# A change to a kernel

A Trainium2 kernel in raw Bass. Each change is traced through the code before it is run; then its result is given, and at the end why.

## The inputs

From the reference program:

~~~python
kernel_name = 'mk_gnn_preln_d2_gnn_r8_a7d9f8'
~~~

The reference program's inputs, by name, type and shape:

~~~text
x: float32 [12500, 32]
src: int32 [400000]
dst: int32 [400000]
edge_attr_16: float32 [400000, 16]
edge_weight: float32 [400000]
L0_gnn_W_bond: float32 [16, 1024]
L0_gnn_b_bond: float32 [1024]
L0_gnn_W_ih: float32 [96, 32]
L0_gnn_W_hh: float32 [96, 32]
L0_gnn_b_ih: float32 [96]
L0_gnn_b_hh: float32 [96]
~~~

## The kernel

This version passes the check below. Parts that the changes do not touch are left out, as marked.

~~~python
from contextlib import ExitStack
import concourse.bass as bass
from concourse import mybir
F32 = mybir.dt.float32
BF16 = mybir.dt.bfloat16
I32 = mybir.dt.int32
ALU = mybir.AluOpType
ACT = mybir.ActivationFunctionType
AX = mybir.AxisListType
P = 128
STEPS = 4
CH = 2
NQ = 4
QP = P // NQ
CPT = QP // CH
J1 = 25
JG = 5
J2 = 16
J3 = 16
GI = 2
TU = 4
RB = 4
GB = 7
JD = 8
BIG = 1 << 23
EPS = 1e-5
W_ONE, W_DST, W_WEIGHT, W_POS_D, W_LO_D, W3 = 16, 17, 18, 19, 20, 21
K1 = 17
MW = 49
def up(a, b):
    return -(-a // b) * b
class Chain:
    def __init__(self, engine, sem, base=0):
        self.engine, self.sem, self.base, self.n = engine, sem, base, 0
    def __call__(self, instruction):
        instruction.then_inc(self.sem, 1)
        self.n += 1
        self.engine.wait_ge(self.sem, self.base + self.n)
def pairs(engine, total, body):
    with engine.Fori(0, total // 2) as i:
        body(i * 2, 0, i)
        body(i * 2 + 1, 1, i)
    if total % 2:
        body(total - 1, 0, total // 2)
def pairs_after_first(engine, total, body):
    body(0, 0, 0, True)
    if total > 2:
        with engine.Fori(0, (total - 1) // 2) as i:
            body(i * 2 + 1, 1, i, False)
            body(i * 2 + 2, 0, i + 1, False)
    if total % 2 == 0:
        body(total - 1, 1, total // 2 - 1, False)
def gnn_program(nc, x, src, dst, attr, weight, w_bond, b_bond, w_ih, w_hh, b_ih, b_hh, out):
    N, D = x.shape
    E = src.shape[0]
    KA = attr.shape[1]
    assert D == 32 and KA == 16 and E % (P * J1) == 0
    HB = up(N, P) // P
    HG = up(HB, GB)
    NG = HG // GB
    T1 = E // P
    IT1 = T1 // J1
    RUN = J2 // 4
    T2 = up(T1 + RUN * HB, 2 * J2)
    NRUN = T2 // RUN
    IT2 = T2 // J2
    assert IT2 % 2 == 0
    T3 = up(-(-(E + N * (CH - 1)) // P), GI * J3)
    IT3 = T3 // J3
    QS = T3 * QP
    QC = QS // CH
    NCH = NQ * QC
    FULL = N // P
    REST = N - FULL * P
    NT = J3 * CPT
    NGR = IT3 // GI
    GW = GI * NT
    CT = GW // TU
    HT = NT // CT
    USES = ((NGR + 1) // 2, NGR // 2)
    CS = NGR - 2
    KI = up(STEPS * CS * JD, J1) // J1
    assert STEPS * CS * JD >= T1 and KI > IT1
    assert T3 * P < BIG and T2 * P < BIG and HB <= P and HB * D <= 7 * 512 and NGR % 2 == 1 and NRUN % 4 == 0
    assert RB == 2 * GI and GI * HT == TU and CT <= P and GW <= 512
    r3 = nc.dram_tensor("edges_by_node", [T3 * P, W3], F32).ap()
    m2_all = nc.dram_tensor("messages_by_bucket", [T2 * P + RB * P * J3, MW], F32).ap()
    m2 = m2_all[0:T2 * P]
    st = nc.dram_tensor("chunk_sums", [NCH, D], F32).ap()
    ht = nc.dram_tensor("h_table", [HG * P, D], F32).ap()
    gx = nc.dram_tensor("g_by_chunk", [NCH, D], F32).ap()
    gs = nc.dram_tensor("g_of_every_chunk", [NCH, D], F32).ap()
    flags = nc.dram_tensor("carry_flags", [NCH, 1], F32).ap()
    keys_d = nc.dram_tensor("source_keys", [E], F32).ap()
    lo_d_s = nc.dram_tensor("source_low_keys", [E], BF16).ap()
    outer = ExitStack()
    with outer:
# ... lines 98 to 133 left out
        def hold(engine):
            engine.sem_inc(s_seen, 1)
# ... lines 136 to 140 left out
        with ExitStack() as sort:
# ... lines 142 to 418 left out
            s_sc = [sem(f"rows_scattered{b}") for b in range(2)]
# ... lines 420 to 439 left out
            with ExitStack() as c3:
# ... lines 441 to 488 left out
                def _(sp):
                    def low_keys(it, b):
                        sp.wait_ge(s_ot, it * NS + NS)
                        hold(sp)
# ... lines 493 to 498 left out
                    def load(it, b, i):
# ... lines 500 to 502 left out
                        hold(sp)
                        sp.dma_start(key_row[b][:], keys_d[e].unsqueeze(0).broadcast_to([P, EI])).then_inc(s_kr[b], 16)
                        sp.wait_ge(s_row, it + 1)
                        hold(sp)
# ... lines 507 to 522 left out
                def _(pe):
# ... lines 524 to 527 left out
                    def body(it, b, i, first):
                        for s in range(NS):
# ... lines 530 to 536 left out
                            else:
                                pe.wait_ge(s_bxr, t)
                                was = at - S if s or b else 2 * J1 - S
                                hold(pe)
# ... lines 541 to 548 left out
                            for k, (j0, j1) in enumerate(BATCHES):
                                pe.wait_ge(s_nf, t * NB3 + k + 1)
                                hold(pe)
# ... lines 552 to 555 left out
                                if k == 0:
                                    pe.wait_ge(s_lr, t + 1)
                                    hold(pe)
# ... lines 559 to 564 left out
                def _(act):
# ... lines 566 to 587 left out
                    def make_row(it, b, i):
                        act.wait_ge(s_ld[b], i * 48 + 48)
                        act.wait_ge(s_sc[b], i * (16 * J1))
# ... lines 591 to 608 left out
                def _(dve):
# ... lines 610 to 664 left out
                    def place_m2_b(ch, b):
                        pos = row[b][:, :, W_POS_D].bitcast(I32)
                        ch(dve.tensor_scalar(pos, si[:], P - 1, L2, ALU.bitwise_and, ALU.logical_shift_left))
                        ch(dve.tensor_tensor(ti[:], ti[:], pos, ALU.bitwise_or))
                        ch(dve.tensor_scalar(si[:], si[:], 7 + L2, 7 + L2, ALU.logical_shift_right, ALU.logical_shift_left))
                        dve.tensor_tensor(pos, si[:], ti[:], ALU.bitwise_or).then_inc(s_place, 1)
                    stages = (place_r3_a, place_r3_b, place_r3_c, place_m2_a, place_m2_b)
                    def place_stage(n, ch, it, b, i):
                        if n == 0:
                            dve.wait_ge(s_lk, it * NS + NS)
                            dve.wait_ge(s_bp, it * NS + NS)
                            dve.wait_ge(s_rp, it * NS + 3 * NS)
                            dve.wait_ge(s_sc[b], i * (16 * J1))
                            dve.wait_ge(s_place, it + 2)
                        stages[n](ch, b)
                    take_keys(0, 0)
                    for n in (1, 2, 3):
                        builds[n](0, 0)
                    def body(it, b, i, first):
                        ch = Chain(dve, s_v3, (it - 1) * KP + base) if not first else None
                        by_tile = key_row[b][:].rearrange("l (u p) -> l u p", u=J1)
                        for s in range(NS):
                            t = it * NS + s
                            tiles = slice(s * S, (s + 1) * S)
                            dve.wait_ge(s_bx, t + 1)
                            if s == 0:
                                dve.wait_ge(s_obd, it + 1)
                            dve.wait_ge(s_bp, t)
                            dve.tensor_tensor(prod_b[:], bank(nextb), o_bd[:, b * J1 + s * S:b * J1 + s * S + S, :], ALU.mult).then_inc(s_bxr, 1)
                            if s == 0:
                                dve.wait_ge(s_kr[b], i * 16 + 16)
                                dve.wait_ge(s_kf, it + 1)
                            dve.wait_ge(s_rp, t + 2 * NS)
                            for j0, j1 in BATCHES:
                                for j in range(j0, j1):
                                    u, m = s * S + j, j - j0 + 1
                                    last = dve.scalar_tensor_tensor(out=junk[j][:, 0:m, :], in0=by_tile[:, u - m + 1:u + 1, :], scalar=key_f[b][:, u:u + 1],
                                                                    in1=pcon[:, 3 - m:3, :], op0=ALU.is_equal, op1=ALU.mult,
                                                                    accum_out=rep_[b][:, u:u + 1])
                            last.then_inc(s_rp, 1)
                            dve.wait_ge(s_bxr, t + 1)
                            dve.tensor_reduce(bpos[b][:, tiles], prod_b[:], AX.X, ALU.add).then_inc(s_bp, 1)
                            if s < len(builds):
                                builds[s](it + 1, 1 - b)
                            dve.wait_ge(s_look, t + 1)
                            if s == 0:
                                dve.wait_ge(s_oh, it * 2 + 2)
                            dve.wait_ge(s_lk, t)
                            dve.tensor_tensor(prod_l[:], bank(plook[(b + s) % 2]), o_hi[b][:, tiles, :], ALU.mult).then_inc(s_lr, 1)
                            if not first:
                                place_stage(s, ch, it - 1, 1 - b, i + b - 1)
                            dve.wait_ge(s_lr, t + 3)
                            dve.tensor_reduce(look[b][:, tiles], prod_l[:], AX.X, ALU.add).then_inc(s_lk, 1)
                        assert first or ch.n == KP, ch.n
                    pairs_after_first(dve, IT1, body)
                    last = IT1 - 1
                    ch = Chain(dve, s_v3, last * KP + base)
                    for n in range(len(stages)):
                        place_stage(n, ch, last, last % 2, last // 2)
                @block.gpsimd
                def _(pool):
                    def clear_flags(columns):
                        for h in columns:
                            pool.indirect_dma_start(
                                out=flags, out_offset=bass.IndirectOffsetOnAxis(ap=flag_at[:, h:h + 1], axis=0),
                                in_=zrow[:], in_offset=None, bounds_check=NCH - 1, oob_is_err=False).then_inc(s_flag, 16)
                    clear_flags(range(HB // 2))
                    def scatter(it, b, i):
                        pool.wait_ge(s_row, it + 3)
# ... lines 734 to 739 stand in the diff
                    pairs(pool, IT1, scatter)
                    pool.wait_ge(s_sc[0], 16 * J1 * ((IT1 + 1) // 2))
                    pool.wait_ge(s_sc[1], 16 * J1 * (IT1 // 2))
        lay = ExitStack()
        with lay:
            sb, _ = alloc(lay)
            cat = sb("agg_h_one", [P, HG, 2 * D + 2])
            wb = sb("w_bond_blocks", [P, K1, P])
            wx = sb("w_gru", [2 * D + 2, 4 * D])
            mask4 = sb("chunk_of_row", [P, CPT])
            mean = sb("mean", [P, HG])
            var = sb("var", [P, HG])
            dis = sb("deg_inv_sqrt", [P, HG])
            s_x = sem("x_loaded")
            s_xz = sem("x_cleared")
            s_w = sem("weights_loaded")
            s_wz = sem("weights_cleared")
            s_sq = sem("sqrt_wanted")
            s_sqd = sem("sqrt_done")
            s_h0 = sem("h0_stored")
            s_ln = [0]
            def norm_relu(dve, ch, xin, xout, tmp, c=slice(0, HG)):
                wide = [P, c.stop - c.start, D]
                m, v = mean[:, c], var[:, c]
                ch(dve.tensor_reduce(m, xin, AX.X, ALU.add))
                ch(dve.tensor_scalar(m, m, 1.0 / D, None, ALU.mult))
                ch(dve.tensor_tensor(tmp, xin, m.unsqueeze(2).broadcast_to(wide), ALU.subtract))
                ch(dve.tensor_tensor(xout, tmp, tmp, ALU.mult))
                ch(dve.tensor_reduce(v, xout, AX.X, ALU.add))
                ch(dve.tensor_scalar(v, v, 1.0 / D, EPS, ALU.mult, ALU.add))
                dve.sem_inc(s_sq, 1)
                s_ln[0] += 1
                dve.wait_ge(s_sqd, s_ln[0])
                ch(dve.reciprocal(m, v))
                ch(dve.tensor_tensor(tmp, tmp, m.unsqueeze(2).broadcast_to(wide), ALU.mult))
                ch(dve.tensor_scalar(xout, tmp, 0.0, None, ALU.max))
            def node_rows(table, rows):
                return table[0:rows].rearrange("(h l) d -> l h d", l=P)
            with ExitStack() as c6:
                sb, pb = alloc(c6)
                wl = sb("w_bond_rows", [P, K1, D])
                wlt = sb("w_bond_cols", [P, K1, D])
                wg = sb("w_gru_rows", [2 * D, 3, D])
                wgt = sb("w_gru_cols", [2 * D, 3, D])
                xs = sb("x_nodes", [P, HG, D])
                tmp = sb("ln_tmp", [P, HG, D])
                pn = sb("pn", [P, 1])
                pni = sb("pni", [P, 1], I32)
                block = c6.enter_context(nc.Block())
                @block.sync
                def _(sp):
                    sp.wait_ge(s_xz, 1)
                    n = 1
                    sp.dma_start(xs[:, 0:FULL, :], node_rows(x, FULL * P)).then_inc(s_x, 16)
                    if REST:
                        sp.dma_start(xs[0:REST, FULL, :], x[FULL * P:N, :]).then_inc(s_x, 16)
                        n = 2
                    sp.wait_ge(s_wz, 1)
                    for q in range(NQ):
                        rows = wl[q * D:(q + 1) * D]
                        sp.dma_start(rows[:, 0:KA, :], w_bond.rearrange("k (i j) -> i k j", j=D)).then_inc(s_w, 16)
                        sp.dma_start(rows[:, KA, :], b_bond.rearrange("(i j) -> i j", j=D)).then_inc(s_w, 16)
                    sp.dma_start(wg[0:D], w_ih.rearrange("(b g) j -> g b j", g=D)).then_inc(s_w, 16)
                    sp.dma_start(wg[D:2 * D], w_hh.rearrange("(b g) j -> g b j", g=D)).then_inc(s_w, 16)
                    sp.dma_start(wx[2 * D:2 * D + 1, 0:3 * D], b_ih.rearrange("(a g) -> a g", a=1)).then_inc(s_w, 16)
                    sp.dma_start(wx[2 * D + 1:2 * D + 2, 0:2 * D], b_hh[0:2 * D].rearrange("(a g) -> a g", a=1)).then_inc(s_w, 16)
                    sp.dma_start(wx[2 * D + 1:2 * D + 2, 3 * D:4 * D], b_hh[2 * D:3 * D].rearrange("(a g) -> a g", a=1)).then_inc(s_w, 16)
                    sp.wait_ge(s_xz, 2)
                    sp.dma_start(node_rows(ht, HG * P), cat[:, :, D:2 * D]).then_inc(s_h0, 16)
                    sp.wait_ge(s_h0, 16)
                @block.gpsimd
                def _(pool):
                    for h in range(HB // 2, HB):
                        pool.indirect_dma_start(
                            out=flags, out_offset=bass.IndirectOffsetOnAxis(ap=flag_at[:, h:h + 1], axis=0),
                            in_=zrow[:], in_offset=None, bounds_check=NCH - 1, oob_is_err=False).then_inc(s_flag, 16)
                    pool.wait_ge(s_flag, 16 * HB)
                @block.scalar
                def _(act):
                    act.wait_ge(s_sq, 1)
                    act.sqrt(var[:], var[:]).then_inc(s_sqd, 1)
                @block.vector
                def _(dve):
                    ch = Chain(dve, s_cv, steps_v[0])
                    ch(dve.memset(xs[:, FULL:HG, :], 0.0)) if FULL < HG else None
                    dve.sem_inc(s_xz, 1)
                    ch(dve.memset(wx[:], 0.0))
                    dve.sem_inc(s_wz, 1)
                    ch(dve.memset(wb[:], 0.0))
                    ch(dve.memset(cat[:], 1.0))
                    ch(dve.tensor_copy(pni[:], part_f[:]))
                    ch(dve.tensor_scalar(pni[:], pni[:], QP - 1, CH.bit_length() - 1, ALU.bitwise_and, ALU.logical_shift_right))
                    ch(dve.tensor_copy(pn[:], pni[:]))
                    ch(dve.tensor_scalar(mask4[:], iota1_f[:, 0:CPT], -1.0, pn[:, 0:1], ALU.add, ALU.is_equal))
                    dve.wait_ge(s_x, 16 * (2 if REST else 1))
                    norm_relu(dve, ch, xs[:], cat[:, :, D:2 * D], tmp[:])
                    dve.sem_inc(s_xz, 1)
                    dve.wait_ge(s_w, 16 * (2 * NQ + 5))
                    ch(dve.transpose(wlt[:].rearrange("p k j -> p (k j)"), wl[:].rearrange("p k j -> p (k j)")))
                    for q in range(NQ):
                        a = q * D
                        ch(dve.tensor_copy(wb[a:a + D, :, a:a + D], wlt[a:a + D]))
                    ch(dve.transpose(wgt[:].rearrange("p k j -> p (k j)"), wg[:].rearrange("p k j -> p (k j)")))
                    ch(dve.tensor_copy(wx[0:D, 0:3 * D], wgt[0:D].rearrange("p k j -> p (k j)")))
                    ch(dve.tensor_copy(wx[D:2 * D, 0:2 * D], wgt[D:2 * D, 0:2].rearrange("p k j -> p (k j)")))
                    ch(dve.tensor_copy(wx[D:2 * D, 3 * D:4 * D], wgt[D:2 * D, 2]))
                    steps_v[0] += ch.n
            s_rec = [sem(f"rec3_loaded{j}") for j in range(RB)]
            s_hg = [sem(f"h_gathered{j}") for j in range(RB)]
            s_fl = [sem(f"carry_flags_loaded{b}") for b in range(2)]
            s_a = sem("a_made")
            s_hb = sem("h_spread")
            s_t = sem("outer_in_psum")
            s_ts = sem("outer_copied")
            s_msg = sem("messages")
            s_scan = sem("scanned")
            s_tr = sem("scan_transposed")
            s_sc = sem("scan_copied")
            s_st = [sem(f"scan_stored{b}") for b in range(2)]
            s_cr = sem("carries_loaded")
            s_g = [sem(f"sums_gathered{g}") for g in range(NG)]
            s_agg = sem("aggregated")
            s_catt = sem("cat_transposed")
            s_ct = sem("cat_t_copied")
            s_gate = sem("gates_in_psum")
            s_sig = sem("sigmoid_done")
            s_pre = sem("pre_tanh")
            s_tanh = sem("tanh_done")
            s_new = sem("h_new")
            s_hw = sem("h_stored")
            s_v6 = sem("step_chain")
            s_do = sem("dst_onehots_of_group")
            s_dc = sem("dst_of_group_counted")
            s_dd = sem("degrees_added")
            s_dk = sem("dst_keys_in_psum")
            rows3 = r3.rearrange("(i p u) w -> i p (u w)", p=P, u=J3)
            st_rows = st.rearrange("(q i c) d -> i c q d", q=NQ, c=CT)
            flag_rows = flags.rearrange("(q g c) w -> g (w q) c", q=NQ, c=GW)
            GPB = 2
# ... lines 879 to 885 stand in the diff
                rec = [sb(f"rec3_{j}", [P, J3, W3]) for j in range(RB)]
                hb = [sb(f"h_rows{j}", [P, J3, D]) for j in range(RB)]
                hq = [sb(f"h_by_quarter{b}", [P, J3, NQ, D]) for b in range(2)]
                am = [sb(f"a_masked{b}", [P, J3, K1, CPT]) for b in range(2)]
                ts = [sb(f"outer_sums{b}", [P, K1, GW]) for b in range(2)]
                fl = [sb(f"carry_flags{b}", [P, GW]) for b in range(2)]
                sc = [sb(f"scan{b}", [P, GW]) for b in range(2)]
                sct = [sb(f"scan_t{b}", [P, TU, P]) for b in range(2)]
                cr = sb("carries", [P, NQ - 1, D])
                tail = hq[0][:].rearrange("p u q d -> p (u q d)")
                ends = [0]
                for width in (GB * D, GB * P, GB * 2 * D, GB * D, GB * D):
                    ends.append(ends[-1] + width)
                assert ends[-1] <= J3 * NQ * D
                crt, ct, rz, tn, tw = [tail[:, a:z].rearrange("p (h d) -> p h d", h=GB) for a, z in zip(ends, ends[1:])]
                ct = ct[0:2 * D + 2]
                sums = ts[0][:].rearrange("p k c -> p (k c)")[:, 0:HG * D].rearrange("p (h d) -> p h d", d=D)
                pt = [pb(f"outer{k}", [P, GPB, 512]) for k in range(RING)]
                pm = pb("msg_psum", [P, 512])
                px = pb("scan_t_psum", [P, TU, P])
                pg = pb("gates", [P, 8, P])
                mask_ps = pg[:, GB, 0:CPT]
                quarter_ps = pg[:, GB, CPT:CPT + NQ]
                dst_ps = pg[:, GB, CPT + NQ:CPT + NQ + 2 * JD]
                o_dl = sb("dst_low_onehots", [P, JD, P], BF16)
                o_dh = sb("dst_bucket_onehots", [P, JD, HB], BF16)
                lo_all = lo_d[:].rearrange("p i u -> p (i u)")
                hi_all = hi_d[:].rearrange("p i u -> p (i u)")
                block = c7.enter_context(nc.Block())
                def nsteps(eng, body):
                    with eng.Fori(0, STEPS) as s:
                        body(s)
                def groups_of_step(eng, s, body):
                    body(s * IT3, s * NGR, 0, 0, 0, 0)
                    body(s * IT3 + GI, s * NGR + 1, 1, 0, 1, 1)
                    with eng.Fori(1, NGR // 2) as i:
                        body(s * IT3 + i * (2 * GI), s * NGR + i * 2, 0, i, i * 2, 2)
                        body(s * IT3 + i * (2 * GI) + GI, s * NGR + i * 2 + 1, 1, i, i * 2 + 1, 2)
                    body(s * IT3 + (NGR - 1) * GI, s * NGR + NGR - 1, 0, NGR // 2, NGR - 1, 2)
                @block.sync
                def _(sp):
                    def step(s):
                        def group(n0, ng, b, i, g, past):
                            for j in range(GI):
                                sp.wait_ge(s_a, n0 + j + 1)
                                sp.wait_ge(s_hb, n0 + j + 1)
                                sp.dma_start(rec[b * GI + j][:], rows3[bass.ds(g * GI + j, 1)].rearrange("a p w -> (a p) w")).then_inc(s_rec[b * GI + j], 16)
                            sp.wait_ge(s_scan, ng + 1)
                            sp.dma_start(fl[b][:], flag_rows[bass.ds(g, 1)].rearrange("a q c -> (a q) c")
                                         .unsqueeze(1).broadcast_to([NQ, QP, GW])).then_inc(s_fl[b], 16)
                        groups_of_step(sp, s, group)
                        for b in range(2):
                            sp.wait_ge(s_st[b], s * (16 * TU * USES[b]) + 16 * TU * USES[b])
                        for q in range(NQ - 1):
                            sp.dma_start(cr[:, q, :], st[QC * (q + 1) - 1:QC * (q + 1), :].broadcast_to([P, D])).then_inc(s_cr, 16)
                        for g in range(NG):
                            sp.wait_ge(s_new, s * NG + g + 1)
                            sp.dma_start(ht[g * GB * P:(g + 1) * GB * P].rearrange("(h l) d -> l h d", l=P),
                                         cat[:, g * GB:(g + 1) * GB, D:2 * D]).then_inc(s_hw, 16)
                        sp.wait_ge(s_hw, s * (16 * NG) + 16 * NG)
                        hold(sp)
                    nsteps(sp, step)
                @block.gpsimd
                def _(pool):
                    def step(s):
                        pool.wait_ge(s_hw, s * (16 * NG))
                        hold(pool)
                        def group(n0, ng, b, i, g, past):
                            for j in range(GI):
                                r = b * GI + j
                                pool.wait_ge(s_rec[r], (s * USES[b] + i) * 16 + 16)
# ... lines 957 to 964 stand in the diff
                                        in_offset=bass.IndirectOffsetOnAxis(ap=rec[r][:, u, W_DST:W_DST + 1].bitcast(I32), axis=0)
                                    ).then_inc(s_hg[r], 16)
                        groups_of_step(pool, s, group)
                        for b in range(2):
                            pool.wait_ge(s_st[b], s * (16 * TU * USES[b]) + 16 * TU * USES[b])
                        hold(pool)
                        for g in range(NG):
                            for h in range(g * GB, (g + 1) * GB):
                                pool.indirect_dma_start(
                                    out=sums[:, h, :], out_offset=None, in_=st,
                                    in_offset=bass.IndirectOffsetOnAxis(ap=last_chunk[:, h:h + 1], axis=0)).then_inc(s_g[g], 16)
                    nsteps(pool, step)
                @block.vector
                def _(dve):
                    K = 2 * (NQ - 1) * NG + 3 * NG
                    V0 = 5 + NQ
                    dve.memset(sc[1][:], 0.0).then_inc(s_v6, 1)
                    dve.tensor_copy(mask_ps, mask4[:]).then_inc(s_v6, 1)
                    dve.memset(quarter_ps, 0.0).then_inc(s_v6, 1)
                    dve.memset(node_d[:], 0.0).then_inc(s_v6, 1)
                    dve.wait_ge(s_v6, 4)
                    for q in range(NQ):
                        dve.memset(pg[q * QP:(q + 1) * QP, GB, CPT + q:CPT + q + 1], 1.0).then_inc(s_v6, 1)
                    dve.wait_ge(s_v6, V0 - 1)
                    dve.sem_inc(s_do, 1)
                    dve.sem_inc(s_dd, 1)
                    dve.sem_inc(s_a, RB)
                    dve.sem_inc(s_hb, RB)
                    dve.sem_inc(s_scan, 2)
                    def step(s):
                        def make_a(n, b, i, j):
                            r = b * GI + j
                            dve.wait_ge(s_rec[r], (s * USES[b] + i) * 16 + 16)
                            dve.wait_ge(s_t, n * NB + NB)
                            dve.tensor_tensor(am[j][:], rec[r][:, :, 0:K1].unsqueeze(3).broadcast_to([P, J3, K1, CPT]),
                                              mask_ps.unsqueeze(1).unsqueeze(1).broadcast_to([P, J3, K1, CPT]),
                                              ALU.mult).then_inc(s_a, 1)
                        def spread_h(n, b, i, j):
                            r = b * GI + j
                            dve.wait_ge(s_hg[r], (s * USES[b] + i) * (16 * J3) + 16 * J3)
                            dve.wait_ge(s_t, n * NB + NB)
                            dve.tensor_tensor(hq[j][:], hb[r][:].unsqueeze(2).broadcast_to([P, J3, NQ, D]),
                                              quarter_ps.unsqueeze(1).unsqueeze(3).broadcast_to([P, J3, NQ, D]),
                                              ALU.mult).then_inc(s_hb, 1)
                        def scan(ng, b, uses):
                            dve.wait_ge(s_msg, ng + 3)
                            dve.wait_ge(s_fl[b], uses * 16 + 16)
                            dve.wait_ge(s_scan, ng + 2)
                            dve.wait_ge(s_tr, ng + 1)
                            dve.tensor_tensor_scan(sc[b][:], fl[b][:], pm[:, 0:GW],
                                                   sc[1 - b][:, GW - 1:GW], ALU.mult, ALU.add).then_inc(s_scan, 1)
                        def take_dst(g):
                            tiles = bass.ds(s * (CS * JD) + (g - 2) * JD, JD)
                            dve.wait_ge(s_do, s * CS + g - 1)
                            dve.tensor_copy(dst_ps[:, 0:JD], lo_all[:, tiles])
                            dve.tensor_copy(dst_ps[:, JD:2 * JD], hi_all[:, tiles]).then_inc(s_dk, 1)
                        def onehots_of_dst(g):
                            dve.wait_ge(s_dk, s * CS + g - 1)
                            dve.wait_ge(s_dc, s * CS + g - 1)
                            dve.tensor_tensor(o_dl[:], iota_b[:].unsqueeze(1).broadcast_to([P, JD, P]),
                                              dst_ps[:, 0:JD].unsqueeze(2).broadcast_to([P, JD, P]), ALU.is_equal)
                            dve.tensor_tensor(o_dh[:], iota_b[:, 0:HB].unsqueeze(1).broadcast_to([P, JD, HB]),
                                              dst_ps[:, JD:2 * JD].unsqueeze(2).broadcast_to([P, JD, HB]), ALU.is_equal).then_inc(s_do, 1)
                        def add_degrees(g):
                            dve.wait_ge(s_dc, s * CS + g)
                            dve.wait_ge(s_dd, s * CS + g - 1)
                            dve.tensor_tensor(node_d[:, 0:HB], node_d[:, 0:HB], px[:, 0, 0:HB], ALU.add).then_inc(s_dd, 1)
                        def group(n0, ng, b, i, g, past, last=False):
                            if past == 2:
                                scan(ng - 2, b, s * USES[b] + i - 1)
                                take_dst(g)
                            spread_h(n0, b, i, 0)
                            make_a(n0 + 1, b, i, 1)
                            if past == 2:
                                onehots_of_dst(g)
                                add_degrees(g)
                            spread_h(n0 + 1, b, i, 1)
                            if b == 0 and not last:
                                make_a(n0 + GI, 1, i, 0)
# ... lines 1044 to 1052 left out
                        scan(s * NGR + NGR - 2, 1, s * USES[1] + USES[1] - 1)
                        scan(s * NGR + NGR - 1, 0, s * USES[0] + USES[0] - 1)
# ... lines 1055 to 1092 left out
                def _(pe):
                    pe.sem_inc(s_dc, 1)
                    pe.sem_inc(s_t, 2 * NB)
                    pe.sem_inc(s_msg, 2)
                    pe.sem_inc(s_tr, 2)
                    def step(s):
# ... lines 1099 to 1106 left out
                        def count_dst(ng, g_):
                            pe.wait_ge(s_do, s * CS + g_)
                            pe.wait_ge(s_sc, ng + 1)
                            hold(pe)
# ... lines 1111 to 1113 left out
                        def turn_scan(ng, b):
                            pe.wait_ge(s_scan, ng + 3)
                            pe.wait_ge(s_sc, ng + 1)
                            hold(pe)
# ... lines 1118 to 1120 left out
                        def group(n0, ng, b, i, g_, past):
                            for j in range(GI):
                                pe.wait_ge(s_a, n0 + (j + RB + 1))
                                pe.wait_ge(s_hb, n0 + (j + RB + 1))
                                for g in range(NB):
                                    if g == NB // 2 and j == 1 and past == 2:
                                        pe.wait_ge(s_dd, s * CS + g_)
                                        turn_scan(ng - 2, b)
                                    if g == NB - 2 and j == 0 and past == 2:
                                        count_dst(ng - 2, g_)
                                    pe.wait_ge(s_ts, n0 * NB + (j * NB + g + 1))
                                    for u in range(GPB):
                                        last = pe.matmul(pt[g % RING][:, u, 0:KC], hq[j][:, g * GPB + u, :, :].rearrange("p q d -> p (q d)"),
                                                         am[j][:, g * GPB + u, :, :].rearrange("p k c -> p (k c)"), start=True, stop=True)
                                    last.then_inc(s_t, 1)
                                    if past:
                                        k = j * NB + g
                                        weigh(ng - 1, 1 - b, n0 * NB + RING, k, k + 1 if k < GI * NB - 1 else K1)
                        groups_of_step(pe, s, group)
                        turn_scan(s * NGR + NGR - 2, 1)
                        weigh(s * NGR + NGR - 1, 0, s * (IT3 * NB) + IT3 * NB + RING, 0, K1)
# ... lines 1142 to 1156 left out
                def _(act):
                    act.sem_inc(s_ts, RING)
                    act.sem_inc(s_sc, 1)
                    def step(s):
                        def store(ng, b, uses, g_):
                            act.wait_ge(s_tr, ng + 3)
                            act.wait_ge(s_st[b], uses * (16 * TU))
                            act.copy(sct[b][0:CT], px[0:CT]).then_inc(s_sc, 1)
                            act.wait_ge(s_sc, ng + 2)
# ... lines 1166 to 1168 left out
                        def group(n0, ng, b, i, g_, past):
                            act.wait_ge(s_msg, ng + 1)
                            for j in range(GI):
                                for g in range(NB):
                                    act.wait_ge(s_t, n0 * NB + (j * NB + g + 1 + 2 * NB))
                                    w = GPB * CPT
# ... lines 1175 to 1178 left out
                            if past == 2:
                                store(ng - 2, b, s * USES[b] + i - 1, g_ - 2)
                        groups_of_step(act, s, group)
                        store(s * NGR + NGR - 2, 1, s * USES[1] + USES[1] - 1, NGR - 2)
                        store(s * NGR + NGR - 1, 0, s * USES[0] + USES[0] - 1, NGR - 1)
# ... lines 1184 to 1211 left out
            s_ms = [sem(f"messages_scattered{r}") for r in range(RB)]
# ... lines 1213 to 1222 left out
            with ExitStack() as c8:
# ... lines 1224 to 1283 left out
                def _(dve):
# ... lines 1285 to 1325 left out
                    def rows(g, b, i):
                        for j in range(GI):
# ... lines 1328 to 1330 left out
                            dve.wait_ge(s_ms[r], i * (16 * J3))
# ... lines 1332 to 1339 left out
                                              ALU.mult).then_inc(s_mm, 1)
                            dve.wait_ge(s_mm, n * MP + (MP * RB + 4))
                            dve.tensor_tensor(ix[r][:], ix[r][:], fx[r][:], ALU.add).then_inc(s_mm, 1)
                            dve.wait_ge(s_q1, n + 1)
                            dve.tensor_tensor(prest[j % 2][:], pmsg[j % 2][:], part_of[r][:, :, 0:D], ALU.subtract).then_inc(s_mm, 1)
                            dve.wait_ge(s_q2, n + 1)
                            dve.wait_ge(s_mm, n * MP + (MP * RB + 7))
                            dve.tensor_tensor(part_of[r][:, :, 2 * D:3 * D], prest[j % 2][:], part_of[r][:, :, D:2 * D],
                                              ALU.subtract).then_inc(s_mm, 1)
                    message_groups(dve, spread, rows)
                @block.scalar
                def _(act):
                    act.wait_ge(s_sq, 2)
                    act.sqrt(var[:], var[:]).then_inc(s_sqd, 1)
                    for k in range(NSEG):
                        c = slice(k * SEG, k * SEG + SEG)
                        act.wait_ge(s_sq, 3 + k)
                        act.sqrt(var[:, c], var[:, c]).then_inc(s_sqd, 1)
                    act.sem_inc(s_gc, 1)
                    def spread(g, b, i):
                        act.wait_ge(s_gtb, g + 3)
                        act.wait_ge(s_gst[b], i * (16 * TU))
                        act.copy(gc[b][0:CT], pgb[0:CT]).then_inc(s_gc, 1)
                        act.wait_ge(s_gc, g + 2)
                        for t in range(TU):
                            act.dma_start(gs_rows[bass.ds(g * GI + t // HT, 1), t % HT].rearrange("a k q d -> (a k) q d"),
                                          gc[b][0:CT, t, :].rearrange("c (q d) -> c q d", d=D)).then_inc(s_gst[b], 16)
                    def parts_of_rows(g, b, i):
                        for j in range(GI):
                            n = g * GI + j
                            act.wait_ge(s_mm, n * MP + (MP * RB + 5))
                            act.copy(part_of[b * GI + j][:, :, 0:D], pmsg[j % 2][:]).then_inc(s_q1, 1)
                            act.wait_ge(s_mm, n * MP + (MP * RB + 7))
                            act.copy(part_of[b * GI + j][:, :, D:2 * D], prest[j % 2][:]).then_inc(s_q2, 1)
                    message_groups(act, spread, parts_of_rows)
                    for b in range(2):
                        act.wait_ge(s_gst[b], 16 * TU * USES[b])
                @block.tensor
                def _(pe):
                    pe.wait_ge(s_sv, 1)
                    pe.matmul(pgb[:, 0, 0:1], sv[:].rearrange("p q d -> p (q d)"), ones_f[:, 0:1], start=True, stop=True).then_inc(s_ini, 1)
                    pe.sem_inc(s_gt, 2)
                    pe.sem_inc(s_gtb, 2)
                    def spread(g, b, i):
                        pe.wait_ge(s_gl[b], i * (16 * TU) + 16 * TU)
                        pe.wait_ge(s_gsc, g + 2)
                        hold(pe)
                        for t in range(TU):
                            last = pe.transpose(pgt[:, t * CT:(t + 1) * CT], gl[b][0:CT, t, :], ident_f[0:CT, 0:CT])
                        last.then_inc(s_gt, 1)
                        pe.wait_ge(s_gpm, g + 1)
                        pe.wait_ge(s_gc, g + 1)
                        hold(pe)
                        for t in range(TU):
                            last = pe.transpose(pgb[0:CT, t, :], gpm[:, t // HT, (t % HT) * CT:(t % HT + 1) * CT], ident_f[:])
                        last.then_inc(s_gtb, 1)
                    message_groups(pe, spread, lambda g, b, i: None)
                @block.gpsimd
                def _(pool):
                    for h in range(HB):
                        if h % SEG == 0:
                            pool.wait_ge(s_g7, h // SEG + 1)
                        pool.indirect_dma_start(
                            out=gx, out_offset=bass.IndirectOffsetOnAxis(ap=flag_at[:, h:h + 1], axis=0),
                            in_=sums[:, h, :], in_offset=None, bounds_check=NCH - 1, oob_is_err=False).then_inc(s_gs, 16)
                    def rows(g, b, i):
                        for j in range(GI):
                            r = b * GI + j
                            pool.wait_ge(s_mm, (g * GI + j) * MP + (MP * RB + MP))
                            hold(pool)
                            for u in range(J3):
                                pool.indirect_dma_start(
                                    out=m2_all, out_offset=bass.IndirectOffsetOnAxis(ap=ix[r][:, u:u + 1], axis=0),
                                    in_=ms[r][:, u, :], in_offset=None).then_inc(s_ms[r], 16)
                    message_groups(pool, lambda g, b, i: None, rows)
                    for r in range(RB):
                        pool.wait_ge(s_ms[r], 16 * J3 * USES[r // GI])
            s_ldn = [sem(f"messages_loaded{b}") for b in range(4)]
            s_on = sem("onehots_n")
            s_sum = sem("messages_summed")
            s_acc0 = sem("sums_cleared")
            s_z8 = sem("zeros_8")
            s_y = sem("y_made")
            s_out = sem("out_stored")
            rows8 = m2.rearrange("(i p u) w -> i p (u w)", p=P, u=J2)
            with ExitStack() as c9:
                sb, pb = alloc(c9)
                mr = [sb(f"mr{b}", [P, J2, MW]) for b in range(4)]
                rows_b = [m[:].bitcast(BF16) for m in mr]
                assert IT2 % 4 == 0
                def quads(engine, body):
                    with engine.Fori(0, IT2 // 4) as i:
                        for b in range(4):
                            body(i * 4 + b, b, i)
                on = [sb(f"on{b}", [P, J2, P], BF16) for b in range(2)]
                zero = sb("zero8", [P, 512])
                y = sb("y", [P, HB, D])
                acc = pb("node_sums", [P, 7 * 512])
                block = c9.enter_context(nc.Block())
                @block.sync
                def _(sp):
                    def load(it, b, i):
                        sp.wait_ge(s_sum, it + 1)
                        hold(sp)
                        sp.dma_start(mr[b][:], rows8[bass.ds(it, 1)].rearrange("a p w -> (a p) w")).then_inc(s_ldn[b], 16)
                    quads(sp, load)
                    sp.wait_ge(s_y, 1)
                    n = 0
                    if FULL:
                        sp.dma_start(node_rows(out, FULL * P), y[:, 0:FULL, :]).then_inc(s_out, 16)
                        n += 16
                    if REST:
                        sp.dma_start(out[FULL * P:N, :], y[0:REST, FULL, :]).then_inc(s_out, 16)
                        n += 16
                    sp.wait_ge(s_out, n)
                @block.vector
                def _(dve):
                    dve.memset(zero[:], 0.0).then_inc(s_z8, 1)
                    def build(it, b, i):
                        dve.wait_ge(s_ldn[b], i * 16 + 16)
                        dve.wait_ge(s_sum, it + 3)
                        by_two = [P, J2, P // 2, 2]
                        dve.tensor_tensor(on[b % 2][:].rearrange("p n (w k) -> p n w k", k=2),
                                          iota1_b[:].rearrange("p (w k) -> p w k", k=2).unsqueeze(1).broadcast_to(by_two),
                                          rows_b[b][:, :, 3 * D:3 * D + 2].unsqueeze(2).broadcast_to(by_two), ALU.is_equal).then_inc(s_on, 1)
                    quads(dve, build)
                    dve.wait_ge(s_sum, IT2 + 4)
                    ch = Chain(dve, s_cv, steps_v[0])
                    ch(dve.tensor_tensor(y[:], acc[:, 0:HB * D].rearrange("p (h d) -> p h d", d=D),
                                         dis[:, 0:HB].unsqueeze(2).broadcast_to([P, HB, D]), ALU.mult))
                    dve.tensor_tensor(y[:], y[:], xs[:, 0:HB, :], ALU.add).then_inc(s_y, 1)
                @block.tensor
                def _(pe):
                    pe.sem_inc(s_sum, 4)
                    pe.wait_ge(s_z8, 1)
                    for k in range(7):
                        pe.matmul(acc[:, 512 * k:512 * k + 512], zero[:, 0:P], zero[:], start=True, stop=False, skip_group_check=True)
                    def body(it, b, i):
                        regs = hi_registers(pe, pack_d, it)
                        pe.wait_ge(s_on, it + 1)
                        hold(pe)
                        for u in range(J2):
                            for k in range(3):
# ... lines 1483 to 1504 left out
~~~

## The check

Each version is built for the chip and then run in the instruction-level simulator with its race detector on. The run must end, and the outputs must be finite and agree with the reference within bounds. A version can fail by a data race, a semaphore race, a deadlock, NaN or inf, wrong values, a read of memory that it has not written, or a refusal by the build. The simulator fills memory that was never written with NaN and refuses most reads of bytes that still belong to an earlier tile.

## Change 1, to the kernel above

~~~diff
--- before.py
+++ after.py
@@ -734,6 +734,9 @@
                         pool.wait_ge(s_place, it + 3)
                         hold(pool)
                         for u in range(J1):
+                            if u in (8, 16):
+                                pool.wait_ge(s_sc[b], i * (16 * J1) + 16 * u)
+                                hold(pool)
                             pool.indirect_dma_start(
                                 out=r3, out_offset=bass.IndirectOffsetOnAxis(ap=place[b][:, u:u + 1], axis=0),
                                 in_=row[b][:, u, :], in_offset=None).then_inc(s_sc[b], 16)
@@ -879,7 +882,6 @@
             NB = J3 // GPB
             RING = 2
             HALF = J3 // 2
-            LATER = HALF + 2
             KC = K1 * CPT
             with ExitStack() as c7:
                 sb, pb = alloc(c7)
@@ -957,8 +959,15 @@
                                 pool.wait_ge(s_hb, n0 + j + 1)
                                 hold(pool)
                                 for u in range(J3):
-                                    if u in (0, LATER) and past:
-                                        pool.wait_ge(s_t, n0 * NB + (j * NB + NB + (HALF // GPB if u else 0)))
+                                    if u == 0 and past:
+                                        pool.wait_ge(s_t, n0 * NB + (j * NB + NB))
+                                        hold(pool)
+                                    if u == 0 and (j or past):
+                                        other = b * GI if j else (1 - b) * GI + GI - 1
+                                        pool.wait_ge(s_hg[other], (s * USES[b if j else 1 - b] + i) * (16 * J3) + (16 * J3 if j or b else 0))
+                                        hold(pool)
+                                    if u == HALF:
+                                        pool.wait_ge(s_hg[r], (s * USES[b] + i) * (16 * J3) + 16 * u)
                                         hold(pool)
                                     pool.indirect_dma_start(
                                         out=hb[r][:, u, :], out_offset=None, in_=ht,
~~~

### Trace

1. Hunks in order.
 - Hunk 1: `scatter` (Pool) gets, at u = 8 and u = 16, a wait on `s_sc[b]` and a `hold`. It sits beside the DMAs that read `place[b]` and `row[b]` and write `r3`.
 - Hunk 2: the constant `LATER` (10) goes.
 - Hunk 3: in the gathers into `hb[r]`, the `s_t` wait at u = 10 goes and the one at u = 0 stays. New waits appear on `s_hg[other]` at u = 0 and on `s_hg[r]` at u = 8, each with `hold`.
 - No buffer, shape, PSUM bank or access pattern changes.

2. Hunk 1, can the threshold be reached? Each DMA gives `.then_inc(s_sc[b], 16)` and J1 = 25, so one call adds 400. The tail wait `16 * J1 * ((IT1 + 1) // 2)` agrees with 400 per use.
 - b = 0, i = 0: before u = 8, eight DMAs are issued, total 128, and the wait asks 0 + 128. Before u = 16 it asks 256 and 256 are issued.
 - b = 1, i = 3: the base is 1200; the waits ask 1328 and 1456, with exactly that much issued.
 - Last call for an odd IT1: `body(total - 1, 0, total // 2)` gives i = IT1 // 2, which is the number of earlier b = 0 calls.
 The Pool queue therefore waits only for DMAs it has already issued, and these need nothing later from Pool.

3. Can a different set of increments meet those thresholds? The Trainium skill's DMA page warns that two DMAs sharing a semaphore can fill each other's count, so a value short of the full sum does not identify which landed. Here the threshold equals the sum of everything issued on `s_sc[b]` so far, and DMA 8 is not issued until the wait has passed. All eight must have landed in full, so the meaning is unique. The other parity uses its own semaphore. The readers `act.wait_ge(s_sc[b], i * (16 * J1))` and the same DVE wait ask for multiples of 400, the sum of all complete earlier uses. The next use cannot start before its `s_row` and `s_place` waits, and those are fed by ACT and DVE after their own waits on the previous use. The new waits only split the issue of one use, so these meanings are unchanged.

4. Hunk 2: does a use of `LATER` remain? The printed use is in the removed line `if u in (0, LATER) and past`. No other printed line names it. `HALF` is still defined and is 8.

5. Hunk 3, the removed wait. What did `s_t` at u = 10 order? Its threshold was n·NB + NB + 4 with n = n0 + j and NB = 8. PE starts the count at `2 * NB`, so it meant that half of tile n-1's matmuls were done. The matmuls read `hq[j]` and `am[j]`, whereas the gathers write `hb[r]`, read `rec[r]` and read `ht`. Question: does anything else keep `hb[r][:, 10:16]` from being overwritten early?
 - Last reader of `hb[r]`: `spread_h` of tile n-4, since RB = 4 inside a step. DVE starts `s_hb` at 4 and adds 1 per tile, so completion of tile n-4 is value 4 + (n-4) + 1 = n + 1.
 - Pool has `pool.wait_ge(s_hb, n0 + j + 1)`, the same number, before u = 0.
 Every u of the tile is covered, and the removed line was not needed for this buffer.

6. At a step boundary the ring does not continue by four. Take NGR = 9, IT3 = 18. The last group of step 0 has tiles 16, 17 in r = 0, 1; step 1 begins with tiles 18, 19 again in r = 0, 1. Then `s_hb >= 19` would cover only tile 14. What covers tile 16's read? Before groups begin, `pool.wait_ge(s_hw, s * (16 * NG))` waits for stores which SP issues after `s_new`, and SP first waits for all `s_st` of the step. The stored scans of the last group come from PE matmuls of tiles 16, 17, through scan and transpose, and these follow `spread_h` of those tiles. The removed wait was never present for this group (`past` = 0), so that ordering is untouched. For tiles 20, 21 (past = 1) r = 2, 3 were last used by tiles 14, 15, which precede the same boundary.

7. Do the `rec` buffers rely on the lost wait? SP reloads `rec[r]` after `s_a` and `s_hb` reach n + 1. `spread_h` of tile n-4 increments `s_hb` only after `s_hg[r]` shows all 16 gathers landed, so the offsets have been read. At the gathers, `s_rec[r]` is waited as before. `sums`, aliased on `ts[0]`, is filled only after both `s_st` waits; those are far stronger than `s_t` and stay.

8. The new wait on `s_hg[other]`, by case. Each tile adds 16·16 = 256. With NGR = 9, USES = (5, 4).
 - Group 0 (b = 0, i = 0, past = 0), j = 0: `(j or past)` is false, no wait. j = 1: other = 0, threshold (5s + 0)·256 + 256; tile 0's gathers were just issued, total equal.
 - Group 1 (b = 1, i = 0, past = 1), j = 0: other = 0·GI + 1 = 1, threshold (5s)·256 + 256, equal to what group 0's j = 1 issued. j = 1: other = 2, threshold (4s + 0)·256 + 256, just issued.
 - Group 2 (b = 0, i = 1), j = 0: other = 2 + 1 = 3, threshold (4s + 1)·256 + 0; buffer 3 has had 4s + 1 uses. Equal.
 - Last group (b = 0, i = 4), j = 0: other = 3, (4s + 4)·256; buffer 3 has finished its four uses of the step. Equal. j = 1: other = 0, (5s + 5)·256. Equal.
 An off-by-one for b = 0, where the partner is from i-1, was the suspicion; `(16 * J3 if j or b else 0)` closes it.

9. The wait at u = HALF: threshold base + 128, with eight gathers of this use issued. Were earlier uses of `s_hg[r]` fully landed, so the base is solid? The threshold is the total issued anyway, so reaching it needs every one. DVE's wait is at base + 256, not reachable before the second half is issued and lands. DVE's wait also precedes its `s_hb`, which gates the next use's increments, so no later increment overtakes it.

10. Deadlock between queues? Pool's `s_t` wait at u = 0 asks (n+1)·8, minus the initial 16 that is tiles through n-2. PE needs `spread_h` of tile n-2, which needs gathers already issued. The new waits depend only on DMA completion. Removing the u = 10 wait takes a dependency away.

11. Mechanics. The thresholds use the same register forms `(s * USES[b] + i) * (16 * J3) + const` as the lines around; `b`, `j` and `u` are Python integers, so the conditions fold at trace time. `hold` adds to `s_seen`, whose declaration and any other use are left out; the printed code only increments it. Register pressure on Pool for the extra expressions cannot be counted from the printed lines.

12. Weighing. No fault was found. The riskiest access is the gather into `hb[r][:, 10:16]`, now free of the second `s_t` wait; `pool.wait_ge(s_hb, n0 + j + 1)` closes it. The new waits all ask for exactly the sum already issued on their own semaphore. The forecast is that the change limits outstanding Pool DMAs and the version passes.

Verdict before the run: it passes the check (chance of passing: 93 in 100).

### Result

The version passed the check. It also gave the right result on a Trainium2 chip.

## Why change 1 passed

A near version failed with a semaphore race:

~~~text
SemaphoreRace: Pool (I-2545) waits for semaphore $126 rows_scattered0 >= 16, which can be met by Pool (I-2529) (incremented it to 16) and also by Pool (I-2538) (incremented it to 64): on hardware the wait may pass after either.
~~~

From that version to this one (the hunks that bear on the fault; one other is left out):

~~~diff
--- before.py
+++ after.py
@@ -23,5 +23,4 @@
 GB = 7
 JD = 8
-IN_AIR = 4
 BIG = 1 << 23
 EPS = 1e-5
@@ -736,6 +735,7 @@
                         hold(pool)
                         for u in range(J1):
-                            if u >= IN_AIR and u % 2 == 0:
-                                pool.wait_ge(s_sc[b], i * (16 * J1) + 16 * (u - IN_AIR + 1))
+                            if u in (8, 16):
+                                pool.wait_ge(s_sc[b], i * (16 * J1) + 16 * u)
+                                hold(pool)
                             pool.indirect_dma_start(
                                 out=r3, out_offset=bass.IndirectOffsetOnAxis(ap=place[b][:, u:u + 1], axis=0),
@@ -961,12 +960,14 @@
                                 hold(pool)
                                 for u in range(J3):
-                                    if u in (0, LATER) and past:
-                                        pool.wait_ge(s_t, n0 * NB + (j * NB + NB + (HALF // GPB if u else 0)))
+                                    if u == 0 and past:
+                                        pool.wait_ge(s_t, n0 * NB + (j * NB + NB))
                                         hold(pool)
-                                    if u == 2 and (j or past):
+                                    if u == 0 and (j or past):
                                         other = b * GI if j else (1 - b) * GI + GI - 1
                                         pool.wait_ge(s_hg[other], (s * USES[b if j else 1 - b] + i) * (16 * J3) + (16 * J3 if j or b else 0))
-                                    if u >= IN_AIR and u % 2 == 0:
-                                        pool.wait_ge(s_hg[r], (s * USES[b] + i) * (16 * J3) + 16 * (u - IN_AIR + 1))
+                                        hold(pool)
+                                    if u == HALF:
+                                        pool.wait_ge(s_hg[r], (s * USES[b] + i) * (16 * J3) + 16 * u)
+                                        hold(pool)
                                     pool.indirect_dma_start(
                                         out=hb[r][:, u, :], out_offset=None, in_=ht,
@@ -1417,6 +1418,4 @@
                             hold(pool)
                             for u in range(J3):
-                                if u >= IN_AIR and u % 2 == 0:
-                                    pool.wait_ge(s_ms[r], i * (16 * J3) + 16 * (u - IN_AIR + 1))
                                 pool.indirect_dma_start(
                                     out=m2_all, out_offset=bass.IndirectOffsetOnAxis(ap=ix[r][:, u:u + 1], axis=0),
~~~

The easiest place to break was a partial wait on a semaphore shared by several Pool DMAs in flight. `16 * u` in `pool.wait_ge(s_sc[b], i * (16 * J1) + 16 * u)` keeps it right: at u = 8 of the first use, eight DMAs are issued, their sum is 128 and the wait asks 128, so all eight must have landed. At u = 16 both numbers are 256.

The near version asked `16 * (u - IN_AIR + 1)` with `IN_AIR = 4`. At u = 4 that is 16, while four DMAs, worth 64, are issued. The message has exactly these numbers: `rows_scattered0 >= 16`, met by I-2529 at 16 and also by I-2538 at 64. They are likely the first and fourth scatters. The rule in the message is that a wait must not be satisfiable by an increment that is ordered neither after the wait nor after the increments it counts. The DMA page of the Trainium skill gives the hardware reason: engines finish independently, so DMAs in flight on one semaphore can fill each other's count.

The gather waits follow the same repair. At `u == HALF` the use's share is 128 of 128 issued. The `s_hg[other]` threshold equals everything issued on that semaphore. The near form of the `s_ms[r]` wait is gone.

The `s_t` wait dropped at u = 10 protected nothing in `hb[r]`: `pool.wait_ge(s_hb, n0 + j + 1)` already covers the reader four tiles back.

The trace in hindsight. The forecast was right. Steps 2 and 3 decided it: the scatter thresholds equal all that was issued, 128 and 256 on a base of 400 per use, so the count has one meaning. Steps 8 and 9 do the same for `s_hg`, and step 5 closes the dropped `s_t` wait, since 4 + (n - 4) + 1 = n + 1. Step 6 and step 8 use NGR = 9 as an example, since the real value is not printed. Step 11 left open the register pressure on Pool and the use of `s_seen`; the build and run passed, and the chip result was right, so the registers sufficed. What `hold` contributes stays unseen.

To carry over. When waits are added to limit DMAs in flight on one shared semaphore, compare each threshold with the sum already issued there; a smaller one, such as 16 of 64, can be met by different DMAs where nothing orders their increments.
